# Gated pair-tensor contraction layer followed by a truncated Fourier mixing layer

A Trainium2 kernel in raw Bass, and a series of changes to it. Each change is traced through the code, then its result is given.

The kernel runs as a sequence of phases, each opening its own SBUF and PSUM tensors and semaphores and passing large results through internal DRAM tensors such as `mixed_d`, `gate_d` and `x1_d`. Within the tiled phases the 512 by 512 grid is cut into `NT` = 64 tiles of `TR` = 8 rows; the engines that walk them use a `tiles` helper, which emits two tiles, a `Fori` loop over pairs, and two last tiles. Tiles alternate between two buffers through `b`, while `j` counts earlier uses of that buffer. In `finish_layer0` the sync queue loads and stores, the tensor engine makes token statistics, the output product and the Fourier rows, the scalar engine squares and copies, the pool engine makes scales and adds a row, and the vector engine forms `x1`. Explicit semaphore counts order all of this, so each wait names how many increments the producer must have made.

## The inputs

The reference program's inputs, by name, type and shape:

~~~text
x: float32 [1, 512, 512, 64]
L0_conv_sequence_mask: int32 [1, 512]
L0_conv_norm_w: float32 [64]
L0_conv_norm_b: float32 [64]
L0_conv_left_w: float32 [64, 64]
L0_conv_left_b: float32 [64]
L0_conv_right_w: float32 [64, 64]
L0_conv_right_b: float32 [64]
L0_conv_lgate_w: float32 [64, 64]
L0_conv_lgate_b: float32 [64]
L0_conv_rgate_w: float32 [64, 64]
L0_conv_rgate_b: float32 [64]
L0_conv_ogate_w: float32 [64, 64]
L0_conv_ogate_b: float32 [64]
L0_conv_onorm_w: float32 [64]
L0_conv_onorm_b: float32 [64]
L0_conv_out_w: float32 [64, 64]
L0_conv_out_b: float32 [64]
L1_conv_w_real: float32 [64, 64, 12, 12]
L1_conv_w_imag: float32 [64, 64, 12, 12]
~~~

## The kernel

This version passes the check below. Parts that the changes do not touch are left out, as marked.

~~~python
from contextlib import ExitStack
import numpy as np
import concourse.bass as bass
from concourse import mybir
F32 = mybir.dt.float32
BF16 = mybir.dt.bfloat16
I32 = mybir.dt.int32
ALU = mybir.AluOpType
ACT = mybir.ActivationFunctionType
AX = mybir.AxisListType
P = 128
L = 512
C = 64
G = 32
CG = C // G
MODES = 12
M2 = 2 * MODES
TOK = L * L
TR = 8
NT = L // TR
UN = TR // 2
WT = L // P
H = L // 2
EPS = 1e-5
DMA = 16
STATS_T = 256
NCHUNK = TOK // (P * STATS_T)
def host_tables():
    pos = np.arange(L)[:, None] * np.arange(MODES)[None, :] * (2 * np.pi / L)
    fourier = np.concatenate([np.cos(pos), np.sin(pos)], axis=1)
    basis = fourier.reshape(P, WT, M2).astype(np.float32)
    inverse = np.zeros((P, L), np.float32)
    inverse[:M2] = fourier.T / L
    half = np.arange(P) // C
    same = (half[:, None] == half[None, :]).astype(np.float32)
    centre = (np.eye(P) - same / C).astype(np.float32)
    average = (half[:, None] == np.arange(2)[None, :]).astype(np.float32) / C
    part_row = np.arange(3 * 8 * UN) % (8 * UN)
    blocks = np.arange(UN * WT)
    select = (part_row[:, None, None] == 2 * blocks[None, :, None] + half[None, None, :]).astype(np.float32)
    group = np.arange(C) // CG
    pair = (group[:, None] == group[None, :]).astype(np.float32) / CG
    return {
        "t_ident": np.eye(P, dtype=np.float32),
        "t_basis": basis,
        "t_inverse": inverse,
        "t_centre": centre,
        "t_average": average.astype(np.float32),
        "t_select": select,
        "t_pair": pair,
    }
class Tools:
    def __init__(self, nc, ctx, phase):
        self.nc, self.ctx, self.phase = nc, ctx, phase
    def sb(self, name, shape, dt=F32):
        return self.ctx.enter_context(self.nc.sbuf_tensor(f"{self.phase}_{name}", shape, dt))
    def ps(self, name, shape):
        n = int(np.prod(shape[1:]))
        banks = -(-n // 512)
        whole = self.ctx.enter_context(self.nc.psum_tensor(f"{self.phase}_{name}_ps", [shape[0], banks * 512], F32))
# ... lines 61 to 65 left out
    def sem(self, name):
        return self.ctx.enter_context(self.nc.semaphore(f"{self.phase}_{name}"))
def chained(eng, sem, start=0):
    n = [start]
    def link(instruction):
        n[0] += 1
        instruction.then_inc(sem, 1)
        eng.wait_ge(sem, n[0])
    return link
def statistics_of_x(nc, x, keep):
    with ExitStack() as ctx:
        t = Tools(nc, ctx, "st")
        xc = [t.sb(f"x{b}", [P, STATS_T, C]) for b in range(2)]
# ... lines 79 to 96 left out
        def _(sp):
            for b in range(2):
                sp.dma_start(xc[b][:, :, :], x_v[b]).then_inc(loaded[b], DMA)
            with sp.Fori(1, NCHUNK // 2) as j:
                for b in range(2):
                    sp.wait_ge(chunk_done, 2 * j + b - 1)
                    sp.dma_start(xc[b][:, :, :], x_v[2 * j + b]).then_inc(loaded[b], DMA)
        @block.vector
        def _(dve):
            with dve.Fori(0, NCHUNK // 2) as j:
                for b in range(2):
                    dve.wait_ge(loaded[b], DMA * j + DMA)
                    for g in range(G):
                        last = dve.bn_stats(stats[:, g, 2 * j + b, :], xc[b][:, :, CG * g:CG * g + CG])
                    last.then_inc(chunk_done, 1)
            link = chained(dve, step)
            dve.wait_ge(chunk_done, NCHUNK)
            for g in range(G):
                last = dve.bn_aggr(part[:, g, :], stats[:, g, :, :].rearrange("p n s -> p (n s)"))
            link(last)
            dve.tensor_copy(dev[:, :], part[:, :, 0]).then_inc(spread_ready, 1)
            dve.wait_ge(mean_ready, 1)
            link(dve.tensor_copy(keep.mean0[:, :], mean_ps[:, 0:G]))
            link(dve.tensor_tensor(sq[:, :], part[:, :, 0], keep.mean0[:, :], ALU.subtract))
            link(dve.tensor_tensor(spread[:, :], sq[:, :], sq[:, :], ALU.mult))
            dve.tensor_tensor(spread[:, :], spread[:, :], part[:, :, 1], ALU.add).then_inc(spread_ready, 1)
            dve.wait_ge(var_ready, 1)
            dve.tensor_copy(keep.var0[:, :], var_ps[:, 0:G]).then_inc(step, 1)
        @block.gpsimd
        def _(pool):
            pool.memset(ones[:, :], 1.0 / P).then_inc(ones_set, 1)
        @block.tensor
        def _(pe):
            pe.wait_ge(ones_set, 1)
            pe.wait_ge(spread_ready, 1)
            pe.matmul(mean_ps[:, 0:G], ones[:, :], dev[:, :], start=True, stop=True).then_inc(mean_ready, 1)
            pe.wait_ge(spread_ready, 2)
            pe.matmul(var_ps[:, 0:G], ones[:, :], spread[:, :], start=True, stop=True).then_inc(var_ready, 1)
def prepare(nc, ins, tab, keep):
    with ExitStack() as ctx:
# ... lines 137 to 183 left out
        for h in range(2):
            rows = slice(h * C, (h + 1) * C)
            def col(v):
                return v.rearrange("(c o) -> c o", o=1)
            loads.append((nw[rows, :], col(ins["L0_conv_norm_w"])))
# ... lines 189 to 207 left out
        def _(sp):
            for dst, src in loads:
                sp.dma_start(dst, src).then_inc(loaded, DMA)
        @block.gpsimd
        def _(pool):
            pool.memset(w_raw_bd[:, :, :], 0.0).then_inc(pool_set, 1)
            pool.memset(keep.w_bd[:, :, :], 0.0).then_inc(pool_set, 1)
            pool.memset(keep.w2_bd[:, :], 0.0).then_inc(pool_set, 1)
            pool.memset(keep.gbias3[:, :], 0.0).then_inc(pool_set, 1)
            pool.memset(keep.ones_bf[:, :], 1.0).then_inc(pool_set, 1)
            pool.memset(ones_row[:, :], 1.0).then_inc(pool_set, 1)
            pool.memset(keep.ones_col[:, :], 1.0).then_inc(pool_set, 1)
        @block.scalar
        def _(act):
            act.wait_ge(root_in, 1)
            act.activation(root[:, :], rstd[:, :], ACT.Sqrt).then_inc(root_ready, 1)
        @block.tensor
        def _(pe):
            pe.wait_ge(loaded, DMA * len(loads))
            pe.wait_ge(scaled_ready, 1)
            pe.matmul(w_ps[:, :, :], centre[:, :], w_scaled[:, :, :], start=True, stop=True)
            pe.matmul(ow_ps[:, :], centre[:, :], ow_scaled[:, :], start=True, stop=True)
            pe.wait_ge(raw_ready, 1)
            for i in range(4):
                pe.matmul(b_ps[:, i:i + 1], w_raw_bd[:, i, :], nb[:, :], start=True, stop=True)
            pe.matmul(g_ps[:, :], nb[0:C, :], w_raw[0:C, 4, :], start=True, stop=True)
            pe.wait_ge(pool_set, 7)
            pe.matmul(c_ps[:, :], onb_wide[:, :], ow[0:C, :], start=True, stop=False)
            pe.matmul(c_ps[:, :], ones_row[:, :], row_in[:, 1, :], start=False, stop=True)
            pe.wait_ge(row_ready, 1)
            pe.matmul(m_ps[:, :], ones_row[:, :], maskf_row[:, :], start=True, stop=True).then_inc(products, 1)
        @block.vector
        def _(dve):
            link = chained(dve, step)
            dve.wait_ge(loaded, DMA * len(loads))
            dve.wait_ge(pool_set, 7)
            dve.tensor_scalar(ow_scaled[:, :], ow[:, :], onw[:, 0:1], None, ALU.mult)
# ... lines 245 to 285 left out
def project(nc, x, left_d, right_d, gate_d, keep):
    with ExitStack() as ctx:
# ... lines 288 to 329 left out
        block = ctx.enter_context(nc.Block())
        def tiles(eng, body):
            for n in range(2):
                body(n, n, 0)
            with eng.Fori(1, NT // 2 - 1) as j:
                for b in range(2):
                    body(2 * j + b, b, j)
            for b in range(2):
                body(NT - 2 + b, b, NT // 2 - 1)
        def is_first(n):
            return isinstance(n, int) and n < 2
        def has_next(n):
            return not (isinstance(n, int) and n == NT - 1)
        @block.sync
        def _(sp):
            for b in range(2):
                sp.dma_start(xt[b][:, :, :, :], x_v[b]).then_inc(x_loaded[b], DMA)
            def body(n, b, j):
                if not (isinstance(n, int) and n >= NT - 2):
                    sp.wait_ge(xt_ready, UN * n + UN)
                    sp.dma_start(xt[b][:, :, :, :], x_v[n + 2]).then_inc(x_loaded[b], DMA)
                for s in range(2):
                    sp.wait_ge(gated[s], UN * n + UN)
                    sp.dma_start(side_v[s][n], out[s][b][:, :, :].rearrange("p q j -> p (q j)")).then_inc(stored[s][b], DMA)
                sp.wait_ge(g_done, UN * n + UN)
                sp.dma_start(gate_v[n], gout[b][:, :, :, :]).then_inc(stored[2][b], DMA)
            tiles(sp, body)
            for b in range(2):
                for s in range(2):
                    sp.wait_ge(stored[s][b], DMA * (NT // 2))
                sp.wait_ge(stored[2][b], DMA * (NT // 2))
        @block.tensor
        def _(pe):
# ... lines 363 to 418 left out
            def body(n, b, j):
# ... lines 420 to 437 left out
                right(n, 1)
                if nxt:
                    statistics(m, 3, c)
                left(n, 2)
                spread(n, 3, b)
                right(n, 2)
                left(n, 3)
                if nxt:
                    rs_transpose(m)
                right(n, 3)
                if nxt:
                    spread(m, 0, c)
            tiles(pe, body)
        @block.scalar
        def _(act):
            def normalise(n, q, b):
                act.wait_ge(xt_ready, UN * n + q + 1)
                if not is_first(n):
                    act.wait_ge(xn_ready, UN * (n - 2) + q + 1)
                act.activation(gn[b][:, q, :], x_ps[:, :], ACT.Identity, bias=keep.gn_shift[:, 0:1],
                               scale=keep.gn_scale[:, 0:1])
                if not (isinstance(n, int) and n == 0 and q < 2):
                    act.wait_ge(st_ready, UN * n + q - 1)
                act.activation(sq[q % 2][:, :], x_ps[:, :], ACT.Square, bias=keep.gn_shift[:, 0:1],
                               scale=keep.gn_scale[:, 0:1]).then_inc(gn_ready, 1)
            def sigmoid(n, q, s):
                act.wait_ge(gate_ready[s], UN * n + q + 1)
                act.activation(sig[s][:, :], proj_ps[s][1][:, :], ACT.Sigmoid,
                               bias=keep.bias[:, 2 * s + 1:2 * s + 2]).then_inc(sig_ready[s], 1)
            def gate(n, q, b, j):
                act.wait_ge(g_ready, UN * n + q + 1)
                if q == 0 and not is_first(n):
                    act.wait_ge(stored[2][b], DMA * j)
                act.activation(gout[b][:, 2 * q:2 * q + 2, :, :].rearrange("p r t c -> p (r t c)"),
                               g_ps[:, :], ACT.Sigmoid).then_inc(g_done, 1)
            for q in range(UN):
                normalise(0, q, 0)
            def body(n, b, j):
                nxt = has_next(n)
                m, c = n + 1, 1 - b
                if nxt:
                    normalise(m, 0, c)
                for q in range(UN):
                    sigmoid(n, q, 0)
                    if nxt and q < 2:
                        normalise(m, 2 * q + 1, c)
                    sigmoid(n, q, 1)
                    gate(n, q, b, j)
                    if nxt and q == 0:
                        normalise(m, 2, c)
            tiles(act, body)
        @block.gpsimd
        def _(pool):
            pool.memset(power[:, :], -0.5).then_inc(power_set, 1)
            pool.wait_ge(power_set, 1)
            def body(n, b, j):
                pool.wait_ge(small, 5 * n + 5)
                if not (isinstance(n, int) and n == 0):
                    pool.wait_ge(rst_ready, n)
                pool.tensor_tensor(rs[:, :], var_eps[:, :], power[:, :], ALU.pow).then_inc(rs_ready, 1)
            tiles(pool, body)
        @block.vector
        def _(dve):
            def small_chain(n):
                dve.wait_ge(st_ready, UN * n + UN)
                if not (isinstance(n, int) and n == 0):
                    dve.wait_ge(rs_ready, n)
                dve.tensor_copy(st[:, :], st_ps[:, 0:64]).then_inc(small, 1)
                dve.wait_ge(small, 5 * n + 1)
                dve.tensor_tensor(m_sq[:, :], st[:, 0:32], st[:, 0:32], ALU.mult).then_inc(small, 1)
                dve.wait_ge(small, 5 * n + 2)
                dve.tensor_tensor(var[:, :], st[:, 32:64], m_sq[:, :], ALU.subtract).then_inc(small, 1)
                dve.wait_ge(small, 5 * n + 3)
                dve.tensor_scalar(var_eps[:, :], var[:, :], 0.0, EPS, ALU.max, ALU.add).then_inc(small, 2)
# ... lines 512 to 524 left out
            def normal(n, q, b):
                dve.wait_ge(bc_ready, UN * n + q + 1)
                if not (isinstance(n, int) and n == 0 and q < 2):
                    dve.wait_ge(g_ready, UN * n + q - 1)
                dve.tensor_tensor(xn[q % 2][:, :], rs_ps[:, :], gn[b][:, q, :], ALU.mult).then_inc(xn_ready, 1)
            def value(n, q, s, b, j):
                dve.wait_ge(sig_ready[s], UN * n + q + 1)
                dve.wait_ge(val_ready[s], UN * n + q + 1)
                if q == 0 and not is_first(n):
                    dve.wait_ge(stored[s][b], DMA * j)
                dve.scalar_tensor_tensor(out=out[s][b][:, q, :], in0=proj_ps[s][0][:, :],
# ... lines 536 to 540 left out
            def body(n, b, j):
                nxt = has_next(n)
                for q in range(UN):
                    if q < UN - 1:
                        normal(n, q + 1, b)
                    value(n, q, 0, b, j)
                    if q == UN - 1 and nxt:
                        split(n + 1, 1 - b)
                    value(n, q, 1, b, j)
                    if q == 1 and nxt:
                        small_chain(n + 1)
                    if q == UN - 1 and nxt:
                        normal(n + 1, 0, 1 - b)
            tiles(dve, body)
def contract(nc, left_d, right_d, mixed_d, keep):
    with ExitStack() as ctx:
# ... lines 557 to 570 left out
        block = ctx.enter_context(nc.Block())
        def channels(eng, body):
            for n in range(2):
                body(n, n, 0)
# ... lines 575 to 579 left out
        def flat(tile):
            return tile[:, :, :, :].rearrange("p e t j -> p e (t j)")
        def is_first(n):
            return isinstance(n, int) and n < 2
        @block.sync
        def _(sp):
            for b in range(2):
                sp.dma_start(flat(lt[b]), view[0][b]).then_inc(l_loaded[b], DMA)
                sp.dma_start(flat(rt[b]), view[1][b]).then_inc(r_loaded[b], DMA)
            def body(n, b, j):
                more = not (isinstance(n, int) and n >= C - 2)
                if more:
                    sp.wait_ge(masked, n + 1)
                    sp.dma_start(flat(lt[b]), view[0][n + 2]).then_inc(l_loaded[b], DMA)
                    sp.wait_ge(summed, WT * n + WT)
                    sp.dma_start(flat(rt[b]), view[1][n + 2]).then_inc(r_loaded[b], DMA)
                sp.wait_ge(out_dve, 2 * n + 2)
                sp.wait_ge(out_act, 2 * n + 2)
                sp.dma_start(view[2][n], flat(om[b])).then_inc(stored[b], DMA)
            channels(sp, body)
            for b in range(2):
                sp.wait_ge(stored[b], DMA * (C // 2))
        @block.tensor
        def _(pe):
            def body(n, b, j):
                pe.wait_ge(r_loaded[b], DMA * j + DMA)
                pe.wait_ge(masked, n + 1)
                for i in range(WT):
                    if not is_first(n):
                        pe.wait_ge(out_dve if i % 2 == 0 else out_act, 2 * n - 3 + i // 2)
                    for k in range(WT):
                        last = pe.matmul(acc[b][i].rearrange("p (e j) -> p e j", e=2),
                                         rt[b][:, i % 2, k, i // 2:H:2], lm[b][:, :, k, :],
                                         start=(k == 0), stop=(k == WT - 1))
                    last.then_inc(summed, 1)
            channels(pe, body)
        @block.scalar
        def _(act):
            def mask(n, b, j):
                act.wait_ge(l_loaded[b], DMA * j + DMA)
                if not is_first(n):
                    act.wait_ge(summed, WT * n - WT)
                for k in range(WT):
                    last = act.activation(lm[b][:, :, k, :], lt[b][:, :, k, :], ACT.Copy, scale=keep.mask_sq[:, k:k + 1])
                last.then_inc(masked, 1)
            mask(0, 0, 0)
            def body(n, b, j):
                if not (isinstance(n, int) and n == C - 1):
                    mask(n + 1, 1 - b, j + b)
                if not is_first(n):
                    act.wait_ge(stored[b], DMA * j)
                for i in (1, 3):
                    act.wait_ge(summed, WT * n + i + 1)
                    act.activation(om[b][:, :, i, :], acc[b][i].rearrange("p (e j) -> p e j", e=2), ACT.Copy).then_inc(out_act, 1)
            channels(act, body)
        @block.vector
        def _(dve):
            def body(n, b, j):
                if not is_first(n):
                    dve.wait_ge(stored[b], DMA * j)
                for i in (0, 2):
                    dve.wait_ge(summed, WT * n + i + 1)
                    dve.tensor_copy(om[b][:, :, i, :], acc[b][i].rearrange("p (e j) -> p e j", e=2)).then_inc(out_dve, 1)
            channels(dve, body)
def finish_layer0(nc, x, mixed_d, gate_d, x1_d, fourier_d, keep):
    with ExitStack() as ctx:
# ... lines 646 to 652 left out
        x1_sq = t.sb("x1_sq", [P, TR, WT, C])
        four = [t.sb(f"four{b}", [M2, TR, C]) for b in range(2)]
        st = t.sb("st", [P, 64])
        mean_sq = t.sb("mean_sq", [P, 32])
# ... lines 657 to 661 left out
        scale = [t.sb(f"scale{b}", [P, 32]) for b in range(2)]
        y_ps = [t.ps(f"y{k}", [P, L]) for k in range(2)]
        st_ps = t.ps("st", [P, 512])
        f_ps = t.ps("f", [M2, TR * C])
        ss_ps = t.ps("ss", [P, 512])
        m_loaded = [t.sem(f"m_loaded{b}") for b in range(2)]
        x_loaded = [t.sem(f"x_loaded{b}") for b in range(2)]
# ... lines 669 to 675 left out
        rs_ready = t.sem("rs_ready")
        y_ready = t.sem("y_ready")
        y_scaled = t.sem("y_scaled")
        y_shifted = t.sem("y_shifted")
        y_gated = t.sem("y_gated")
        x1_ready = t.sem("x1_ready")
        x1_sq_ready = t.sem("x1_sq_ready")
        f_ready = t.sem("f_ready")
        f_copied = t.sem("f_copied")
        ss_done = t.sem("ss_done")
        ss_copied = t.sem("ss_copied")
        x_v = x.rearrange("a (n r) (p t) c -> (a n) p r t c", r=TR, t=WT)
        x1_v = x1_d.rearrange("(n r) (p t) c -> n p r t c", r=TR, t=WT)
        g_v = gate_d.rearrange("(n r) (p t) c -> n p r t c", r=TR, t=WT)
        m_v = mixed_d.rearrange("e d (n r) j -> n (e d) r j", r=TR)
        f_v = fourier_d.rearrange("m (n r) c -> n m r c", r=TR)
        block = ctx.enter_context(nc.Block())
        def tiles(eng, body):
            for n in range(2):
                body(n, n, 0)
            with eng.Fori(1, NT // 2 - 1) as j:
                for b in range(2):
                    body(2 * j + b, b, j)
            for b in range(2):
                body(NT - 2 + b, b, NT // 2 - 1)
        def is_first(n):
            return isinstance(n, int) and n < 2
        def is_zero(n):
            return isinstance(n, int) and n == 0
        def has_next(n):
            return not (isinstance(n, int) and n == NT - 1)
        @block.sync
        def _(sp):
            def loads(n, b):
                sp.dma_start(mt[b][:, :, :], m_v[n]).then_inc(m_loaded[b], DMA)
                sp.dma_start(gt[b][:, :, :, :], g_v[n]).then_inc(g_loaded[b], DMA)
                sp.dma_start(xt[b][:, :, :, :], x_v[n]).then_inc(x_loaded[b], DMA)
            for b in range(2):
                loads(b, b)
            def body(n, b, j):
                sp.wait_ge(x1_ready, n + 1)
                if not (isinstance(n, int) and n >= NT - 2):
                    loads(n + 2, b)
                sp.dma_start(x1_v[n], x1[b][:, :, :, :]).then_inc(x1_stored[b], DMA)
                sp.wait_ge(f_copied, n + 1)
                sp.dma_start(f_v[n], four[b][:, :, :]).then_inc(f_stored[b], DMA)
            tiles(sp, body)
            for b in range(2):
                sp.wait_ge(x1_stored[b], DMA * (NT // 2))
                sp.wait_ge(f_stored[b], DMA * (NT // 2))
        @block.tensor
        def _(pe):
            def statistics(n, b, j):
                pe.wait_ge(m_loaded[b], DMA * j + DMA)
                pe.wait_ge(sq_ready, n + 1)
                if not is_zero(n):
                    pe.wait_ge(small, 5 * n - 4)
                for r in range(TR):
                    for k in range(2):
                        c = WT * r + 2 * k
# ... lines 736 to 739 left out
            def output(n, q, b):
                if not (is_zero(n) and q < 2):
                    pe.wait_ge(y_scaled, UN * n + q - 1)
                for k in range(WT):
                    last = pe.matmul(y_ps[q % 2][:, P * k:P * k + P], mt[b][:, 2 * q + k // 2, k % 2:H:2], keep.w2_bd[:, :],
                                     start=True, stop=True)
                last.then_inc(y_ready, 1)
            def transform(n, b):
                pe.wait_ge(x1_ready, n + 1)
                if not is_zero(n):
                    pe.wait_ge(f_copied, n)
                for k in range(WT):
                    last = pe.matmul(f_ps[:, :].rearrange("m (r c) -> m r c", c=C), keep.basis[:, k, :],
                                     x1[b][:, :, k, :], start=(k == 0), stop=(k == WT - 1))
                last.then_inc(f_ready, 1)
                pe.wait_ge(x1_sq_ready, n + 1)
                for r in range(TR):
                    for k in range(0, WT, 2):
                        first = is_zero(n) and r == 0 and k == 0
                        final = isinstance(n, int) and n == NT - 1 and r == TR - 1 and k == WT - 2
                        last = pe.matmul(ss_ps[:, 0:1], x1_sq[:, r, k:k + 2, :].rearrange("p t c -> p (t c)"), keep.ones_col[:, 0:1],
                                         start=first, stop=final, skip_group_check=True)
                last.then_inc(ss_done, 1)
            statistics(0, 0, 0)
            def body(n, b, j):
                output(n, 0, b)
                output(n, 1, b)
                if has_next(n):
                    statistics(n + 1, 1 - b, j + b)
                output(n, 2, b)
                output(n, 3, b)
                if not is_zero(n):
                    transform(n - 1, 1 - b)
            tiles(pe, body)
            transform(NT - 1, 1)
        @block.scalar
        def _(act):
            def square(n, b, j):
                act.wait_ge(m_loaded[b], DMA * j + DMA)
                if not is_zero(n):
                    act.wait_ge(st_ready, n)
                act.activation(mt_sq[:, :, :], mt[b][:, :, :], ACT.Square).then_inc(sq_ready, 1)
            def result(n, b, j):
                act.wait_ge(x1_ready, n + 1)
                if not is_zero(n):
                    act.wait_ge(ss_done, n)
                act.activation(x1_sq[:, :, :, :], x1[b][:, :, :, :], ACT.Square).then_inc(x1_sq_ready, 1)
                act.wait_ge(f_ready, n + 1)
                if not is_first(n):
                    act.wait_ge(f_stored[b], DMA * j)
                act.activation(four[b][:, :, :], f_ps[:, :].rearrange("m (r c) -> m r c", c=C),
                               ACT.Copy).then_inc(f_copied, 1)
            square(0, 0, 0)
            def body(n, b, j):
                if has_next(n):
                    square(n + 1, 1 - b, j + b)
                if not is_zero(n):
                    result(n - 1, 1 - b, j - 1 + b)
            tiles(act, body)
            result(NT - 1, 1, NT // 2 - 1)
        @block.gpsimd
        def _(pool):
            pool.memset(power[:, :], -0.5).then_inc(power_set, 1)
            pool.wait_ge(power_set, 1)
            def token_scale(n, b):
                pool.wait_ge(small, 5 * n + 5)
                pool.tensor_tensor(rs[:, :], var_eps[:, :], power[:, :], ALU.pow).then_inc(rs_ready, 1)
                pool.wait_ge(rs_ready, 2 * n + 1)
                if not is_first(n):
                    pool.wait_ge(y_scaled, UN * n - UN)
                pool.tensor_tensor(scale[b][:, :], rs[:, :], keep.mask_tok[:, bass.ts(n, 32)],
                                   ALU.mult).then_inc(rs_ready, 1)
            token_scale(0, 0)
            def body(n, b, j):
                if has_next(n):
                    token_scale(n + 1, 1 - b)
                pool.wait_ge(y_scaled, UN * n + UN)
                y3 = yt[b][:, :, :, :].rearrange("p r t c -> p (r t) c")
                pool.tensor_tensor(y3, y3, keep.c_row[:, :].unsqueeze(1).to_broadcast([P, TR * WT, C]),
                                   ALU.add).then_inc(y_shifted, 1)
            tiles(pool, body)
        @block.vector
        def _(dve):
            def small_chain(n):
                dve.wait_ge(st_ready, n + 1)
                if not is_zero(n):
                    dve.wait_ge(rs_ready, 2 * n)
                dve.tensor_copy(st[:, :], st_ps[:, 0:64]).then_inc(small, 1)
                dve.wait_ge(small, 5 * n + 1)
                dve.tensor_tensor(mean_sq[:, :], st[:, 0:32], st[:, 0:32], ALU.mult).then_inc(small, 1)
                dve.wait_ge(small, 5 * n + 2)
                dve.tensor_tensor(var[:, :], st[:, 32:64], mean_sq[:, :], ALU.subtract).then_inc(small, 1)
                dve.wait_ge(small, 5 * n + 3)
                dve.scalar_tensor_tensor(out=var_m[:, :], in0=var[:, :], scalar=0.0,
                                         in1=keep.mask_tok_sq[:, bass.ts(n, 32)], op0=ALU.max,
                                         op1=ALU.mult).then_inc(small, 1)
                dve.wait_ge(small, 5 * n + 4)
                dve.tensor_scalar(var_eps[:, :], var_m[:, :], EPS, None, ALU.add).then_inc(small, 1)
            def scaled(n, q, b):
                dve.wait_ge(y_ready, UN * n + q + 1)
                if q == 0:
                    dve.wait_ge(rs_ready, 2 * n + 2)
                dve.tensor_tensor(yt[b][:, 2 * q:2 * q + 2, :, :].rearrange("p r t c -> p (r t) c"),
                                  y_ps[q % 2].rearrange("p (t c) -> p t c", c=C),
                                  scale[b][:, 2 * WT * q:2 * WT * q + 2 * WT].unsqueeze(2).to_broadcast([P, 2 * WT, C]),
                                  ALU.mult).then_inc(y_scaled, 1)
            def finish(n, b, j):
                dve.wait_ge(y_shifted, n + 1)
                dve.wait_ge(g_loaded[b], DMA * j + DMA)
                dve.tensor_tensor(yt[b][:, :, :, :], yt[b][:, :, :, :], gt[b][:, :, :, :],
                                  ALU.mult).then_inc(y_gated, 1)
                dve.wait_ge(y_gated, n + 1)
                dve.wait_ge(x_loaded[b], DMA * j + DMA)
                if not is_first(n):
                    dve.wait_ge(x1_stored[b], DMA * j)
                    dve.wait_ge(x1_sq_ready, n - 1)
                    dve.wait_ge(f_ready, n - 1)
                dve.tensor_tensor(x1[b][:, :, :, :], yt[b][:, :, :, :], xt[b][:, :, :, :],
                                  ALU.add).then_inc(x1_ready, 1)
            small_chain(0)
            def body(n, b, j):
                scaled(n, 0, b)
                scaled(n, 1, b)
                if has_next(n):
                    small_chain(n + 1)
                scaled(n, 2, b)
                scaled(n, 3, b)
                finish(n, b, j)
            tiles(dve, body)
            dve.wait_ge(ss_done, NT)
            dve.tensor_copy(keep.sum_sq[:, :], ss_ps[:, 0:1]).then_inc(ss_copied, 1)
def spectral(nc, fourier_d, w_real, w_imag, keep):
    with ExitStack() as ctx:
        t = Tools(nc, ctx, "sp")
        rows = t.sb("rows", [P, M2, WT, C])
        w = t.sb("w", [P, C, MODES, MODES])
        four = t.sb("four", [C, M2, M2])
        xr = t.sb("xr", [C, MODES, MODES])
        xi = t.sb("xi", [C, MODES, MODES])
        xm = t.sb("xm", [P, MODES * MODES, 2])
        mean_in = t.sb("mean_in", [C, 1])
        sq_in = t.sb("sq_in", [P, 1])
# ... lines 882 to 885 left out
        z = t.sb("z", [C, MODES * MODES, 2])
        q = t.sb("q", [C, M2, M2])
        f_ps = t.ps("f", [C, 2, 512])
        s_ps = t.ps("s", [C, 512])
        z_ps = t.ps("z", [C, MODES * MODES, 2])
        q_ps = t.ps("q", [M2, 3, 8, C])
        loaded = t.sem("loaded")
        step = t.sem("step")
# ... lines 894 to 903 left out
        NM = MODES
        @block.sync
        def _(sp):
            sp.dma_start(rows[:, :, :, :], fourier_d.rearrange("m (p t) c -> p m t c", t=WT)).then_inc(loaded, DMA)
            sp.dma_start(w[0:C, :, :, :], w_real).then_inc(loaded, DMA)
            sp.dma_start(w[C:P, :, :, :], w_imag).then_inc(loaded, DMA)
            for h in range(2):
                sp.dma_start(fold[h * C:(h + 1) * C, :], keep.pair_d).then_inc(loaded, DMA)
        @block.tensor
        def _(pe):
            pe.wait_ge(loaded, 5 * DMA)
            for n in range(M2):
                for k in range(WT):
                    last = pe.matmul(f_ps[:, n // NM, M2 * (n % NM):M2 * (n % NM) + M2],
# ... lines 918 to 929 left out
            pe.wait_ge(q_in, 1)
            for n in range(M2):
                last = pe.transpose(q_ps[:, n // 8, n % 8, :], q[:, n, :], keep.ident[0:C, 0:C])
            last.then_inc(q_ready, 1)
        @block.scalar
        def _(act):
            act.wait_ge(root_in, 1)
            act.activation(root[:, :], v[:, 5:6], ACT.Sqrt).then_inc(root_ready, 1)
        @block.vector
        def _(dve):
            link = chained(dve, step)
            dve.wait_ge(f_ready, 1)
            link(dve.tensor_copy(four[:, :, :].rearrange("p (a n) m -> p a (n m)", a=2), f_ps[:, :, 0:NM * M2]))
            dve.tensor_tensor(xr[:, :, :], four[:, 0:NM, 0:NM], four[:, NM:M2, NM:M2], ALU.subtract)
            dve.tensor_tensor(xi[:, :, :], four[:, 0:NM, NM:M2], four[:, NM:M2, 0:NM], ALU.add)
            dve.tensor_scalar(mean_in[:, :], four[:, 0, 0:1], 1.0 / TOK, None, ALU.mult)
            dve.tensor_scalar(sq_in[:, :], keep.sum_sq[:, :], 1.0 / TOK, None, ALU.mult).then_inc(sums_in, 1)
# ... lines 947 to 964 left out
            zr = z[:, :, 0].rearrange("o (n m) -> o n m", m=NM)
            zi = z[:, :, 1].rearrange("o (n m) -> o n m", m=NM)
            dve.tensor_copy(q[:, 0:NM, 0:NM], zr)
            dve.tensor_scalar(q[:, 0:NM, NM:M2], zi, -1.0, None, ALU.mult)
            dve.tensor_scalar(q[:, NM:M2, 0:NM], zi, -1.0, None, ALU.mult)
            dve.tensor_scalar(q[:, NM:M2, NM:M2], zr, -1.0, None, ALU.mult).then_inc(q_in, 1)
            dve.wait_ge(q_ready, 1)
            for a in range(3):
                dve.tensor_copy(keep.spectrum[:, :, 8 * a:8 * a + 8].rearrange("m o n -> m n o"), q_ps[:, a, :, :])
def finish_layer1(nc, x1_d, out, keep):
    with ExitStack() as ctx:
        t = Tools(nc, ctx, "la")
        col = t.sb("col", [P, L, C])
        xt = [t.sb(f"x{b}", [P, TR, WT, C]) for b in range(2)]
        yo = [t.sb(f"yo{b}", [P, TR, WT, C]) for b in range(2)]
        ps = [t.ps(f"ps{k}", [P, L]) for k in range(8)]
        loaded = [t.sem(f"loaded{b}") for b in range(2)]
        stored = [t.sem(f"stored{b}") for b in range(2)]
        col_zero = [t.sem(f"col_zero{h}") for h in range(2)]
        col_ready = t.sem("col_ready")
        col_dve = t.sem("col_dve")
        col_act = t.sem("col_act")
        y_ready = t.sem("y_ready")
        y_done = t.sem("y_done")
        x_v = x1_d.rearrange("(n r) (p t) c -> n p r t c", r=TR, t=WT)
        o_v = out.rearrange("a (n r) (p t) c -> (a n) p r t c", r=TR, t=WT)
        block = ctx.enter_context(nc.Block())
        def tiles(eng, body):
            for n in range(2):
                body(n, n, 0)
            with eng.Fori(1, NT // 2 - 1) as j:
                for b in range(2):
                    body(2 * j + b, b, j)
            for b in range(2):
                body(NT - 2 + b, b, NT // 2 - 1)
        def is_first(n):
            return isinstance(n, int) and n < 2
        @block.sync
        def _(sp):
            for b in range(2):
                sp.dma_start(xt[b][:, :, :, :], x_v[b]).then_inc(loaded[b], DMA)
            def body(n, b, j):
                sp.wait_ge(y_done, WT * n + WT)
                if not (isinstance(n, int) and n >= NT - 2):
                    sp.dma_start(xt[b][:, :, :, :], x_v[n + 2]).then_inc(loaded[b], DMA)
                sp.dma_start(o_v[n], yo[b][:, :, :, :]).then_inc(stored[b], DMA)
            tiles(sp, body)
            for b in range(2):
                sp.wait_ge(stored[b], DMA * (NT // 2))
        @block.tensor
        def _(pe):
            for o in range(C):
                if o >= 8:
                    pe.wait_ge(col_dve if o % 2 == 0 else col_act, (o - 8) // 2 + 1)
                pe.matmul(ps[o % 8][0:M2, :], keep.spectrum[:, o, :], keep.inverse[0:M2, :],
                          start=True, stop=True).then_inc(col_ready, 1)
            pe.wait_ge(col_dve, C // 2)
            pe.wait_ge(col_act, C // 2)
            def body(n, b, j):
                for k in range(WT):
                    if not is_first(n):
                        pe.wait_ge(y_done, WT * (n - 2) + k + 1)
                    pe.matmul(ps[WT * b + k][:, :], keep.inverse[:, k:L:WT],
                              col[:, bass.ts(n, TR), :].rearrange("m r c -> m (r c)"),
                              start=True, stop=True).then_inc(y_ready, 1)
            tiles(pe, body)
        @block.gpsimd
        def _(pool):
            pool.memset(col[:, 0:H, :], 0.0).then_inc(col_zero[0], 1)
        @block.scalar
        def _(act):
            act.wait_ge(col_zero[0], 1)
            act.wait_ge(col_zero[1], 1)
            for o in range(1, C, 2):
                act.wait_ge(col_ready, o + 1)
                act.activation(col[0:M2, :, o], ps[o % 8][0:M2, :], ACT.Copy).then_inc(col_act, 1)
        @block.vector
        def _(dve):
            dve.memset(col[:, H:L, :], 0.0).then_inc(col_zero[1], 1)
            dve.wait_ge(col_zero[0], 1)
            dve.wait_ge(col_zero[1], 1)
            for o in range(0, C, 2):
                dve.wait_ge(col_ready, o + 1)
                dve.tensor_copy(col[0:M2, :, o], ps[o % 8][0:M2, :]).then_inc(col_dve, 1)
            def body(n, b, j):
                dve.wait_ge(loaded[b], DMA * j + DMA)
                if not is_first(n):
                    dve.wait_ge(stored[b], DMA * j)
                for k in range(WT):
                    dve.wait_ge(y_ready, WT * n + k + 1)
                    dve.tensor_tensor(yo[b][:, :, k, :], ps[WT * b + k][:, :].rearrange("p (r c) -> p r c", c=C),
                                      xt[b][:, :, k, :], ALU.add).then_inc(y_done, 1)
            tiles(dve, body)
class Keep:
    pass
def program(nc, ins, tab, out):
    x = ins["x"]
    left_d = nc.dram_tensor("left_d", [2, C, L, H], F32, kind="Internal").ap()
    right_d = nc.dram_tensor("right_d", [2, C, L, H], F32, kind="Internal").ap()
    mixed_d = nc.dram_tensor("mixed_d", [2, C, L, H], F32, kind="Internal").ap()
    gate_d = nc.dram_tensor("gate_d", [L, L, C], F32, kind="Internal").ap()
    x1_d = nc.dram_tensor("x1_d", [L, L, C], F32, kind="Internal").ap()
    fourier_d = nc.dram_tensor("fourier_d", [M2, L, C], F32, kind="Internal").ap()
    with ExitStack() as ctx:
        t = Tools(nc, ctx, "keep")
        k = Keep()
        k.pair_d = tab["t_pair"]
        k.mean0 = t.sb("mean0", [P, G])
        k.var0 = t.sb("var0", [P, G])
        k.gn_scale = t.sb("gn_scale", [P, 1])
        k.gn_shift = t.sb("gn_shift", [P, 1])
        k.ident = t.sb("ident", [P, P])
        k.basis = t.sb("basis", [P, WT, M2])
        k.inverse = t.sb("inverse", [P, L])
        k.average = t.sb("average", [P, 2])
        k.pair = t.sb("pair", [C, C])
        k.select = t.sb("select", [3 * 8 * UN, UN * WT, P], BF16)
        k.w_bd = t.sb("w_bd", [P, 5, P])
        k.bias = t.sb("bias", [P, 4])
        k.w2_bd = t.sb("w2_bd", [P, P])
        k.c_row = t.sb("c_row", [P, C])
        k.gbias3 = t.sb("gbias3", [P, L], BF16)
        k.ones_bf = t.sb("ones_bf", [P, P], BF16)
        k.ones_col = t.sb("ones_col", [P, 1])
        k.mask_sq = t.sb("mask_sq", [P, WT])
        k.mask_tok = t.sb("mask_tok", [P, NT * 32])
        k.mask_tok_sq = t.sb("mask_tok_sq", [P, NT * 32])
        k.sum_sq = t.sb("sum_sq", [P, 1])
        k.spectrum = t.sb("spectrum", [M2, C, M2])
        statistics_of_x(nc, x, k)
        prepare(nc, ins, tab, k)
# ... lines 1096 to 1100 left out
def kernel(**inputs):
    import concourse.bacc as bacc
    from concourse.bass_utils import run_bass_kernel_spmd
    nc = bacc.Bacc("TRN2", target_bir_lowering=False, num_devices=1)
    arrays, ins, tab = {}, {}, {}
    for name, value in inputs.items():
        a = np.ascontiguousarray(value)
        arrays[f"in_{name}"] = a
        ins[name] = nc.dram_tensor(f"in_{name}", a.shape, mybir.dt.from_np(a.dtype), kind="ExternalInput").ap()
    for name, a in host_tables().items():
        a = np.ascontiguousarray(a)
        arrays[name] = a
        tab[name] = nc.dram_tensor(name, a.shape, mybir.dt.from_np(a.dtype), kind="ExternalInput").ap()
    out = nc.dram_tensor("out_0", (1, L, L, C), F32, kind="ExternalOutput").ap()
# ... lines 1115 to 1118 left out
~~~

## The check

Each version is built for the chip and then run in the instruction-level simulator with its race detector on. The run must end, and the outputs must be finite and agree with the reference within bounds. A version can fail by a data race (a PSUM bank conflict among them), a semaphore race, a deadlock, NaN or inf, wrong values, a read of memory that it has not written, or a refusal by the build. The simulator fills memory that was never written with NaN and refuses most reads of bytes that still belong to an earlier tile.

## Change 1, to the kernel above

~~~diff
--- before.py
+++ after.py
@@ -691,9 +691,9 @@
         f_v = fourier_d.rearrange("m (n r) c -> n m r c", r=TR)
         block = ctx.enter_context(nc.Block())
         def tiles(eng, body):
-            for n in range(2):
-                body(n, n, 0)
-            with eng.Fori(1, NT // 2 - 1) as j:
+            for n in range(4):
+                body(n, n % 2, n // 2)
+            with eng.Fori(2, NT // 2 - 1) as j:
                 for b in range(2):
                     body(2 * j + b, b, j)
             for b in range(2):
~~~

In `finish_layer0`, `tiles` now emits four tiles ahead of the `Fori` loop instead of two, and the loop starts at `j` = 2. Two things are to be checked: whether each engine still visits all `NT` tiles once with `b` and `j` matching the tile, and whether the waits on `x1_stored` and `f_stored` in the unrolled tiles 2 and 3 ask for the counts that protect `x1` and `four`.

`NT` is 512 / 8 = 64. The first loop gives `n` = 0, 1, 2, 3 with `b` = 0, 1, 0, 1 and `j` = 0, 0, 1, 1. `eng.Fori(2, NT // 2 - 1)` gives `j` = 2 to 30, so `2 * j + b` covers 4 to 61. The tail adds 62 and 63 with `j` = 31. That is 4 + 58 + 2 = 64 bodies, with `n` = 2j + b in each, and all engines share the helper.

`is_first` is false for 2 and 3, so `finish` waits `x1_stored[b]` at 16 × 1, the store of tile 0 or 1 from that buffer. It also waits `x1_sq_ready` and `f_ready` at `n - 1`, covering the scalar and tensor readers of the same `x1[b]`.

For `four`, bodies 1 and 2 call `result(0, 0, 0)` and `result(1, 1, 0)`, whose buffers are unused. Body 3 calls `result(2, 0, 1)` and waits `f_stored[0]` at 16; body 4, in the loop, calls `result` for tile 3 and waits `f_stored[1]` at 16. Each count is the one earlier store of that buffer.

Verdict: it passes the check.

Result: the version passed the check.

## Change 2, on top of change 1

~~~diff
--- before.py
+++ after.py
@@ -706,20 +706,34 @@
             return not (isinstance(n, int) and n == NT - 1)
         @block.sync
         def _(sp):
-            def loads(n, b):
+            def load_mixed(n, b):
                 sp.dma_start(mt[b][:, :, :], m_v[n]).then_inc(m_loaded[b], DMA)
+            def load_rest(n, b):
                 sp.dma_start(gt[b][:, :, :, :], g_v[n]).then_inc(g_loaded[b], DMA)
                 sp.dma_start(xt[b][:, :, :, :], x_v[n]).then_inc(x_loaded[b], DMA)
             for b in range(2):
-                loads(b, b)
-            def body(n, b, j):
+                load_mixed(b, b)
+                load_rest(b, b)
+            def stores(n, b, load):
                 sp.wait_ge(x1_ready, n + 1)
-                if not (isinstance(n, int) and n >= NT - 2):
-                    loads(n + 2, b)
+                if load:
+                    load_rest(n + 2, b)
                 sp.dma_start(x1_v[n], x1[b][:, :, :, :]).then_inc(x1_stored[b], DMA)
+            def store_rows(n, b):
                 sp.wait_ge(f_copied, n + 1)
                 sp.dma_start(f_v[n], four[b][:, :, :]).then_inc(f_stored[b], DMA)
+            def body(n, b, j):
+                if not (isinstance(n, int) and n >= NT - 2):
+                    sp.wait_ge(y_ready, UN * n + UN)
+                    load_mixed(n + 2, b)
+                if not is_zero(n):
+                    stores(n - 1, 1 - b, load=not (isinstance(n, int) and n >= NT - 1))
+                if not is_first(n):
+                    store_rows(n - 2, b)
             tiles(sp, body)
+            stores(NT - 1, 1, load=False)
+            for n in range(NT - 2, NT):
+                store_rows(n, n % 2)
             for b in range(2):
                 sp.wait_ge(x1_stored[b], DMA * (NT // 2))
                 sp.wait_ge(f_stored[b], DMA * (NT // 2))
@@ -768,10 +782,11 @@
                     statistics(n + 1, 1 - b, j + b)
                 output(n, 2, b)
                 output(n, 3, b)
-                if not is_zero(n):
-                    transform(n - 1, 1 - b)
+                if not is_first(n):
+                    transform(n - 2, b)
             tiles(pe, body)
-            transform(NT - 1, 1)
+            for n in range(NT - 2, NT):
+                transform(n, n % 2)
         @block.scalar
         def _(act):
             def square(n, b, j):
@@ -793,10 +808,11 @@
             def body(n, b, j):
                 if has_next(n):
                     square(n + 1, 1 - b, j + b)
-                if not is_zero(n):
-                    result(n - 1, 1 - b, j - 1 + b)
+                if not is_first(n):
+                    result(n - 2, b, j - 1)
             tiles(act, body)
-            result(NT - 1, 1, NT // 2 - 1)
+            for n in range(NT - 2, NT):
+                result(n, n % 2, NT // 2 - 1)
         @block.gpsimd
         def _(pool):
             pool.memset(power[:, :], -0.5).then_inc(power_set, 1)
@@ -839,6 +855,8 @@
                 dve.wait_ge(y_ready, UN * n + q + 1)
                 if q == 0:
                     dve.wait_ge(rs_ready, 2 * n + 2)
+                    if not is_first(n):
+                        dve.wait_ge(x1_ready, n - 1)
                 dve.tensor_tensor(yt[b][:, 2 * q:2 * q + 2, :, :].rearrange("p r t c -> p (r t) c"),
                                   y_ps[q % 2].rearrange("p (t c) -> p t c", c=C),
                                   scale[b][:, 2 * WT * q:2 * WT * q + 2 * WT].unsqueeze(2).to_broadcast([P, 2 * WT, C]),
~~~

In `finish_layer0`, `transform` and `result` now run two tiles late, the loads and stores are split and reordered, and `scaled` waits on `x1_ready`. Two things are to be checked: whether `load_mixed` overwrites `mt[b]` only after `square`, `statistics` and `output` have read it, and whether the waits among `transform`, `result`, `finish` and the sync queue can all be met in program order.

`output(n, 3, b)` is the last read of `mt[b]` for tile `n`, and each `output` adds one to `y_ready`, so `sp.wait_ge(y_ready, UN * n + UN)` needs all four. `statistics(n)` sits earlier on that queue, and the Trainium skill's "TensorE: Matmul & The Clock Gate" page states that matmuls complete in program order. `statistics(n)` waited `sq_ready` at n + 1, so `square(n)` is finished too. All three readers precede `load_mixed(n + 2, b)`.

In body `n`, `transform(n - 2, b)` needs `finish(n - 2)` and `result(n - 3)`, both from earlier bodies. It makes `f_ready` before it waits `x1_sq_ready`, and `result(n - 2, b, j - 1)` makes `x1_sq_ready` before it waits `f_ready`, so the two interleave. The `square(n + 1)` ahead of `result` needs a load issued in sync body n - 1.

`finish(n)` needs `f_ready` and `x1_sq_ready` at n - 1, which those calls give without it, and `x1_stored[b]` at 16j from sync body n - 1. `scaled(n, 0, b)` needs `finish(n - 2)`. No wait points forward, so no circle forms. Body 2 is unrolled, so `transform(0, 0)` still gets a plain 0 and starts the sum in `ss_ps`.

Verdict: it passes the check.

Result: the version passed the check.

## Change 3, on top of change 1

~~~diff
--- before.py
+++ after.py
@@ -793,10 +793,11 @@
             def body(n, b, j):
                 if has_next(n):
                     square(n + 1, 1 - b, j + b)
-                if not is_zero(n):
-                    result(n - 1, 1 - b, j - 1 + b)
+                if not is_first(n):
+                    result(n - 2, b, j - 1)
             tiles(act, body)
-            result(NT - 1, 1, NT // 2 - 1)
+            for n in range(NT - 2, NT):
+                result(n, n % 2, NT // 2 - 1)
         @block.gpsimd
         def _(pool):
             pool.memset(power[:, :], -0.5).then_inc(power_set, 1)
@@ -864,8 +865,10 @@
                     small_chain(n + 1)
                 scaled(n, 2, b)
                 scaled(n, 3, b)
-                finish(n, b, j)
+                if not is_zero(n):
+                    finish(n - 1, 1 - b, j - 1 + b)
             tiles(dve, body)
+            finish(NT - 1, 1, NT // 2 - 1)
             dve.wait_ge(ss_done, NT)
             dve.tensor_copy(keep.sum_sq[:, :], ss_ps[:, 0:1]).then_inc(ss_copied, 1)
 def spectral(nc, fourier_d, w_real, w_imag, keep):
~~~

In `finish_layer0`, the scalar engine now runs `result` two tiles late and the vector engine runs `finish` one tile late, while `transform` and the loads keep their places. Two things are to be checked: whether `scaled` writes `yt[b]` only after `finish` has read its earlier tile, and whether `transform`'s wait on `x1_sq_ready` can be met given `square`'s wait on `m_loaded` ahead of `result`.

On the vector queue `scaled(n, 0, b)` directly follows `finish(n - 2)`, whose add reads `yt[b]`. It waits `y_ready` at 4n + 1, from `output(n, 0, b)`, which stands behind `statistics(n)` and its wait on `m_loaded[b]`. From tile 2 on, the sync queue issues that load only after `x1_ready` reaches n - 1, which the add itself increments, so the write is ordered. The queue must still get through body 1.

`transform(0, 0)` in tensor body 1 waits `x1_sq_ready` at 1, from `result(0)`, now in scalar body 2 behind `square(3)`. `square(3)` needs `loads(3, 1)`, which the sync queue issues only after `f_copied` reaches 1, also from `result(0)`. That is a circle, yet a closer one is met first.

In sync body 0, `sp.wait_ge(x1_ready, n + 1)` stands before `loads(2, 0)`. Its increment is `finish(0)`, now at the end of vector body 1, behind `small_chain(2)`. That waits `st_ready` at 3; tiles 0 and 1 give two. The third needs `statistics(2, 0, 1)`, which waits `m_loaded[0]` at 32, and only 16 has arrived. The other 16 is `loads(2, 0)`: sync, vector and tensor wait in a ring.

Verdict: it deadlocks.

Result: the version deadlocked.

~~~text
DeadlockException: Deadlock detected!
simulate(): machine quiescent with 6 timeline(s) still parked — deadlock:
  Core 0: SP waits for DVE, DVE waits for PE, PE waits for SP.
  The program has branches, so an instruction said to be still to come may never run.
  Core 0: SP is stuck at I-2968 (DMACopy, kernel.py:710): fi_x1_ready (Sem174) is 0 and must be >= 1. DVE I-4012 (TensorTensor, kernel.py:858) would add 1, but comes 11 instructions after I-3993, where DVE is stuck; 7 more instructions would add to it.
  Core 0: DVE is stuck at I-3993 (EventSemaphore, just before kernel.py:828): fi_st_ready (Sem166) is 2 and must be >= 3. PE I-3201 (Matmult, kernel.py:737) would add 1, but comes 32 instructions after I-3169, where PE is stuck; 5 more instructions would add to it.
[cut]
~~~

## Change 4, to the kernel above

~~~diff
--- before.py
+++ after.py
@@ -768,10 +768,11 @@
                     statistics(n + 1, 1 - b, j + b)
                 output(n, 2, b)
                 output(n, 3, b)
-                if not is_zero(n):
-                    transform(n - 1, 1 - b)
+                if not is_first(n):
+                    transform(n - 2, b)
             tiles(pe, body)
-            transform(NT - 1, 1)
+            for n in range(NT - 2, NT):
+                transform(n, n % 2)
         @block.scalar
         def _(act):
             def square(n, b, j):
~~~

In `finish_layer0`, the tensor engine now runs `transform` two tiles behind `output` instead of one, with the last two calls after the loop. Two things are to be checked: whether the first matmul into `ss_ps` is still issued with `start` true, and whether `result`'s wait on `f_ready` can be met before the tensor engine needs a later `square`'s `sq_ready`.

`first = is_zero(n) and r == 0 and k == 0` is fixed while the code is emitted. Tile 0's `transform(n - 2, b)` now comes from body 2, and `tiles` unrolls only bodies 0 and 1 ahead of its loop, so `n - 2` is a loop expression and `is_zero` is false. No matmul into `ss_ps` has `start` true. That is a fault, but it bites only once `transform` runs.

In sync body 0 the queue issues `loads(2, 0)` and then stands at `sp.wait_ge(f_copied, n + 1)`, needing 1. That comes from `result(0)` in scalar body 1, which squares `x1` and then waits `f_ready` at 1. `f_ready` comes from `transform(0)` in tensor body 2, behind `statistics(3, 1, 1)`.

`statistics(3, 1, 1)` first waits `m_loaded[1]` at 16 × 1 + 16 = 32, and only tile 1's 16 is there. The other 16 is `loads(3, 1)` in sync body 1, behind the `f_copied` wait. Its next wait, `sq_ready` at 4, would fail too, since `square(3)` stands behind `result(0)`. Sync waits for scalar, scalar for tensor, tensor for sync: a deadlock, reached before any `ss_ps` matmul.

Verdict: it deadlocks.

Result: the version deadlocked.

~~~text
DeadlockException: Deadlock detected!
simulate(): machine quiescent with 7 timeline(s) still parked — deadlock:
  Core 0: SP waits for ACT, ACT waits for PE, PE waits for SP.
  The program has branches, so an instruction said to be still to come may never run.
  Core 0: SP is stuck at I-2973 (DMACopy, kernel.py:721): fi_f_copied (Sem177) is 0 and must be >= 1. ACT I-3587 (Activation, kernel.py:791) would add 1, but ACT is stuck at it; 5 more instructions would add to it.
  Core 0: ACT is stuck at I-3587 (Activation, kernel.py:791): fi_f_ready (Sem176) is 0 and must be >= 1. PE I-3289 (Matmult, kernel.py:752) would add 1, but comes 49 instructions after I-3225, where PE is stuck; 5 more instructions would add to it.
[cut]
~~~

## Change 5, on top of change 2

~~~diff
--- before.py
+++ after.py
@@ -691,9 +691,9 @@
         f_v = fourier_d.rearrange("m (n r) c -> n m r c", r=TR)
         block = ctx.enter_context(nc.Block())
         def tiles(eng, body):
-            for n in range(4):
-                body(n, n % 2, n // 2)
-            with eng.Fori(2, NT // 2 - 1) as j:
+            for n in range(2):
+                body(n, n, 0)
+            with eng.Fori(1, NT // 2 - 1) as j:
                 for b in range(2):
                     body(2 * j + b, b, j)
             for b in range(2):
@@ -882,8 +882,10 @@
                     small_chain(n + 1)
                 scaled(n, 2, b)
                 scaled(n, 3, b)
-                finish(n, b, j)
+                if not is_zero(n):
+                    finish(n - 1, 1 - b, j - 1 + b)
             tiles(dve, body)
+            finish(NT - 1, 1, NT // 2 - 1)
             dve.wait_ge(ss_done, NT)
             dve.tensor_copy(keep.sum_sq[:, :], ss_ps[:, 0:1]).then_inc(ss_copied, 1)
 def spectral(nc, fourier_d, w_real, w_imag, keep):
~~~

In `finish_layer0`, `tiles` returns to two tiles ahead of the `Fori` loop, and the vector engine runs `finish` one tile late. Two things are to be checked: whether `finish(n - 1, 1 - b, j - 1 + b)` waits for the right counts before it overwrites `x1`, and whether `transform` for tile 0 still starts the accumulation in `ss_ps` when `n - 2` comes from the loop.

With `n` = 2j + b, `finish(n - 1, 1 - b, j - 1 + b)` gets tile 2j, buffer 0, index j when `b` is 1, and tile 2j - 1, buffer 1, index j - 1 when `b` is 0. `x1_stored` at 16 times that index is the number of earlier stores from the buffer, and `x1_sq_ready` and `f_ready` at one below the tile cover the tile two back. For tile 1, reached from the loop, these counts are 0. The overwrite of `x1` is ordered.

`transform(n - 2, b)` is skipped in bodies 0 and 1, the only ones unrolled ahead of the loop. Tile 0 therefore arrives as `2 * j - 2`, `is_zero` is false, and `first` is false at every call. All 64 × 8 × 2 = 1024 matmuls into `ss_ps[:, 0:1]` accumulate.

`contract` uses eight `acc` tiles of 512 floats, one bank each, so they fill PSUM and `ss_ps` sits on one of them. The Trainium skill's "PSUM — Partial Sum Buffer" page says that a matmul without the first flag adds where the bit is set. The sum reads bytes of the earlier accumulator.

Verdict: it reads memory that it has not written, or goes out of bounds.

Result: the version read memory that it had not written, or went out of bounds.

~~~text
RuntimeError: Attempt to read data for psum tensor fi_ss_ps (id: 29) accessed memory that's potentially conflicting with
  - ct_acc10_ps (line 60, 
~~~
